# Macaron block: gated expert feed-forward, causal attention, second gated expert feed-forward

A Trainium2 kernel in raw Bass, and a series of changes to it. Each change is traced through the code, then its result is given.

Each engine runs its own program inside one `Block`, and counting semaphores order the engines' use of the buffers in SBUF and the eight PSUM banks. Both feed-forward halves (`ffn`) stream steps of expert and token block: the tensor engine fills `H_BANK`, the scalar engine applies the activation into `hid`, the tensor engine multiplies by `w2` into `Y_BANK`, and the vector engine adds the weighted result to `acc`. Attention is a software pipeline of periods built by `run_periods`: in period `c` the tensor engine scores head `c`, forms the scores for the row maxima of head `c + 2`, transposes the maxima of head `c + 1`, projects query and key of head `c + 3`, multiplies head `c - 1` by its values and projects finished head pairs. The first and last periods are unrolled, and the middle ones run four at a time in a `Fori` whose wait counts `cnt` forms from `it`. High and low half-precision parts of the operands keep the products close to single precision.

## The inputs

The reference program's inputs, by name, type and shape:

~~~text
L0_attn_x: float32 [2, 1024, 128]
L0_attn_Wq: float32 [16, 128, 64]
L0_attn_Wk: float32 [16, 128, 64]
L0_attn_Wv: float32 [16, 128, 64]
L0_attn_Wo: float32 [1024, 128]
L0_attn_gamma: float32 [128]
L0_attn_beta: float32 [128]
L0_ffn_shared_w1: float32 [512, 128]
L0_ffn_shared_b1: float32 [512]
L0_ffn_shared_w2: float32 [128, 512]
L0_ffn_shared_b2: float32 [128]
L0_ffn_router_w: float32 [8, 128]
L0_ffn_router_b: float32 [8]
L0_ffn_spec_w1: float32 [8, 512, 128]
L0_ffn_spec_b1: float32 [8, 512]
L0_ffn_spec_w2: float32 [8, 128, 512]
L0_ffn_spec_b2: float32 [8, 128]
~~~

## The kernel

This version passes the check below.

~~~python
import concourse.bass as bass
from concourse import mybir
from contextlib import ExitStack
def macaron_block_kernel(nc, x, w1s, w1e, w2s, w2e, b1s, b1e, b2s, b2e, rw, rb, wq, wk, wv, wo, gamma, beta, out):
    f32, f16, bf16 = mybir.dt.float32, mybir.dt.float16, mybir.dt.bfloat16
    ALU, ACT, AX = mybir.AluOpType, mybir.ActivationFunctionType, mybir.AxisListType
    P = 128
    D = x.shape[2]
    NT = x.shape[1]
    S = 1024
    NB = NT * P // S
    QT = S // P
    E = wq.shape[2]
    NH = wq.shape[1]
    NEX = w1e.shape[1] + 1
    F = w1e.shape[2]
    FC = F // P
    TB = 4
    NBLK = NT // TB
    BLK = TB * P
    EPS, EPS_Y = 1e-5, 1e-3
    W1_UP = 64.0
    WA_UP = 16.0
    M_UP = 64.0
    NEG = -1e30
    SCALE = float(E) ** -0.5
    NHEADS = NB * NH
    VW = E + 1
    PAIRS = NH * E // P
    KCH = [(j, P * j, 512 - P * j) for j in range(4)] + [(j, 512, 512) for j in range(4)] + \
          [(j, P * j, S - P * j) for j in range(4, QT)]
    NCH = len(KCH)
    POFF = [sum(c[2] for c in KCH[:k]) for k in range(NCH)]
    PW = sum(c[2] for c in KCH)
    KIDX = {(j, 0 if q0 < 512 else 1): k for k, (j, q0, n) in enumerate(KCH)}
    DIAG = [k for k, (j, q0, n) in enumerate(KCH) if q0 == P * j]
    QCH = [(i, 0, P * (i + 1)) for i in range(4)] + \
          [c for i in range(4, QT) for c in ((i, 0, 512), (i, 512, P * (i + 1) - 512))]
    assert len(QCH) == NCH
    BLOCKS = [(i, j) for i in range(QT) for j in range(i + 1)]
    BPS = len(BLOCKS) // NCH
    PROJ_SLOTS = {3: 0, 7: 1}
    T_SLOTS = {1: 0, 3: 1}
    WO_SLOTS = {5: 0, 7: 1}
    V_SLOT = 10
    ctx = ExitStack()
    with ctx:
        def sb(name, shape, dt=f32):
            return ctx.enter_context(nc.sbuf_tensor(name, shape, dt))
        def sem(name):
            return ctx.enter_context(nc.semaphore(name))
        bank = [ctx.enter_context(nc.psum_tensor(f"bank{i}", [P, 512], f32)) for i in range(8)]
        res = sb("res", [P, NT, D])
        acc = sb("acc", [P, NT, D])
        xn = sb("xn", [P, NT, D])
        xh = sb("xh", [P, NT * P], f16)
        xl = sb("xl", [P, NT * P], f16)
        stats = sb("stats", [P, NT, 6])
        mv = sb("mv", [P, NT, 2])
        veps = sb("veps", [P, NT])
        sd = sb("sd", [P, NT])
        rstd = sb("rstd", [P, NT])
        w1h = sb("w1h", [P, NEX * F], f16)
        w1l = sb("w1l", [P, NEX * F], f16)
        w2 = sb("w2", [P, NEX, FC, D])
        b1 = sb("b1", [P, NEX * FC])
        b2 = sb("b2", [NEX, D])
        rw_sb = sb("rw_sb", [P, NEX - 1])
        rb_sb = sb("rb_sb", [P, NEX - 1])
        wqk_h = sb("wqk_h", [P, NH * 2 * E], f16)
        wqk_l = sb("wqk_l", [P, NH * 2 * E], f16)
        wqk_h4, wqk_l4 = (w[:, :].rearrange("p (h i e) -> p h i e", i=2, h=NH) for w in (wqk_h, wqk_l))
        wv_h = sb("wv_h", [P, NH * E], f16)
        wv_l = sb("wv_l", [P, NH * E], f16)
        wo_sb = sb("wo_sb", [P, PAIRS, D])
        gam = sb("gam", [P, D])
        bet = sb("bet", [P, D])
        identf = sb("identf", [P, P])
        identh = sb("identh", [P, P], f16)
        identb = sb("identb", [P, P], bf16)
        tri = sb("tri", [P, P], bf16)
        rev = sb("rev", [P, NEX - 1])
        lg = sb("lg", [P, NT, NEX - 1])
        lg2 = sb("lg2", [P, NT, NEX - 1])
        pr = sb("pr", [P, NT, NEX - 1])
        rk = sb("rk", [P, NT, NEX - 1])
        sel = [sb(f"sel{i}", [P, NT, NEX - 1]) for i in range(2)]
        top = [sb(f"top{i}", [P, NT]) for i in range(2)]
        first = sb("first", [P, NT])
        comb = sb("comb", [P, NT, NEX])
        probs = [sb(f"probs{i}", [P, 2 * PW], f16) for i in range(2)]
        ph = [t[:, 0:PW] for t in probs]
        pl = [t[:, PW:2 * PW] for t in probs]
        NRING = 6
        p32 = [sb(f"p32_{i}", [P, 512]) for i in range(NRING)]
        hh = [sb(f"hh{i}", [P, S], f16) for i in range(2)]
        ll = [sb(f"ll{i}", [P, S], f16) for i in range(2)]
        qsks = sb("qsks", [P, 8 * S], f16)
        qs = [qsks[:, i * S:(i + 1) * S] for i in range(4)]
        ks = [qsks[:, (4 + i) * S:(5 + i) * S] for i in range(4)]
        qms = sb("qms", [E + 2, 4 * S], f16)
        qm = [qms[:, i * S:(i + 1) * S] for i in range(4)]
        km = [sb(f"km{i}", [E + 2, S], f16) for i in range(4)]
        vh = [sb(f"vh{i}", [P, QT, VW], f16) for i in range(4)]
        vl = [sb(f"vl{i}", [P, QT, E], f16) for i in range(4)]
        v32 = [sb(f"v32_{i}", [P, QT, E]) for i in range(2)]
        hpair = [sb(f"hpair{i}", [P, QT, 2 * E]) for i in range(NB)]
        hpT = [sb(f"hpT{i}", [P, BLK]) for i in range(2)]
        stage = probs[0][:, :].bitcast(f32)[:, 0:NEX * F]
        xT = probs[1][:, :].bitcast(f32)[:, 0:NT * P]
        hid = [qsks[:, :].bitcast(f32)[:, i * FC * BLK:(i + 1) * FC * BLK].rearrange("p (c n) -> p c n", c=FC)
               for i in range(2)]
        combT = qms[:, :].bitcast(f32)[0:NEX, :]
        mpart = sb("mpart", [P, QT, 2])
        negm = sb("negm", [P, QT])
        mhl = sb("mhl", [P, 2 * QT], f16)
        mrows = sb("mrows", [2 * QT, P], f16)
        rsum = sb("rsum", [P, 2, TB])
        S_BANK, A_BANK, O_BANK, J_BANK, V_BANK = bank[0:2], bank[2:4], bank[4:6], bank[6], bank[7]
        H_BANK, Y_BANK, R_BANK, T_BANK = bank[0:4], bank[4:6], bank[6], bank[6:8]
        x_in, rw_in, w1_in, w2_in, b_in, wa_in, wo_in = (sem(n) for n in
            ("x_in", "rw_in", "w1_in", "w2_in", "b_in", "wa_in", "wo_in"))
        w1s_in, out_done = sem("w1s_in"), sem("out_done")
        const_ready, whi_ready, wlo_ready = sem("const_ready"), sem("whi_ready"), sem("wlo_ready")
        zeroed = sem("zeroed")
        var_ready, sd_ready, xn_ready = sem("var_ready"), sem("sd_ready"), sem("xn_ready")
        xT_psum, xT_ready, xh_ready, xl_ready = sem("xT_psum"), sem("xT_ready"), sem("xh_ready"), sem("xl_ready")
        lg_psum, lgm_ready, pr_ready, comb_ready = sem("lg_psum"), sem("lgm_ready"), sem("pr_ready"), sem("comb_ready")
        h_psum, hid_ready, y_psum, acc_ready = sem("h_psum"), sem("hid_ready"), sem("y_psum"), sem("acc_ready")
        cT_psum, cT_ready, b2_psum, b2_added, res_ready = (sem(n) for n in
            ("cT_psum", "cT_ready", "b2_psum", "b2_added", "res_ready"))
        v_psum, v_ready = sem("v_psum"), sem("v_ready")
        proj_done, hi_ready, lo_ready, stack_in = sem("proj_done"), sem("hi_ready"), sem("lo_ready"), sem("stack_in")
        ph_ready, pl_ready, v32_ready, vl_ready = sem("ph_ready"), sem("pl_ready"), sem("v32_ready"), sem("vl_ready")
        aux_done, max_done, mhl_ready, mT_psum, mrows_ready, mrow_in = (sem(n) for n in
            ("aux_done", "max_done", "mhl_ready", "mT_psum", "mrows_ready", "mrow_in"))
        main_done, exp_done, mask_done, pv_done, norm_done = (sem(n) for n in
            ("main_done", "exp_done", "mask_done", "pv_done", "norm_done"))
        hT_psum, hT_ready, wo_psum, y_ready = sem("hT_psum"), sem("hT_ready"), sem("wo_psum"), sem("y_ready")
        dve_step, pool_step = sem("dve_step"), sem("pool_step")
        def head_of(it, c):
            return it * 2 + c // 2 if it is not None else c // 2
        def cnt(per, it, c, plus=0):
            return per * c + plus if it is None else it * (4 * per) + (per * c + plus)
        def wait_count(eng, s, v):
            if not isinstance(v, int) or v > 0:
                eng.wait_ge(s, v)
        def pair_cnt(per, it, c, plus=0):
            done = 2 * (c // 4) + (c % 2)
            return per * done + plus if it is None else it * (2 * per) + (per * done + plus)
        def ends_pair(n, it, c):
            return live(n, it, c) and n % 4 >= 2
        def live(n, it, c):
            return it is not None or 0 <= n < NHEADS
        FIRST = 2
        LAST = FIRST + (NHEADS - 3 - FIRST) // 4 * 4 - 1
        def run_periods(eng, period):
            for t in range(-3, FIRST):
                period(None, t)
            with eng.Fori(0, (LAST + 1 - FIRST) // 4) as it:
                for c in range(FIRST, FIRST + 4):
                    period(it, c)
            for t in range(LAST + 1, NHEADS + 2):
                period(None, t)
        block = ctx.enter_context(nc.Block())
        @block.sync
        def _(sp):
            sp.dma_start(res[:, :, :], x).then_inc(x_in, 16)
            sp.dma_start(rw_sb[:, :], rw).then_inc(rw_in, 16)
            sp.dma_start(rb_sb[:, :], rb.partition_broadcast(P)).then_inc(rw_in, 16)
            sp.dma_start(stage[:, 0:F], w1s).then_inc(w1s_in, 16)
            sp.dma_start(stage[:, F:], w1e.rearrange("p e f -> p (e f)")).then_inc(w1_in, 16)
            sp.dma_start(b1[:, 0:FC], b1s).then_inc(b_in, 16)
            sp.dma_start(b1[:, FC:], b1e.rearrange("p e f -> p (e f)")).then_inc(b_in, 16)
            sp.dma_start(b2[0:1, :], b2s).then_inc(b_in, 16)
            sp.dma_start(b2[1:NEX, :], b2e).then_inc(b_in, 16)
            sp.dma_start(w2[:, 0], w2s).then_inc(w2_in, 16)
            sp.dma_start(w2[:, 1:], w2e).then_inc(w2_in, 16)
            sp.dma_start(gam[:, :], gamma.partition_broadcast(P)).then_inc(wo_in, 16)
            sp.dma_start(bet[:, :], beta.partition_broadcast(P)).then_inc(wo_in, 16)
            sp.dma_start(wo_sb[:, :, :], wo).then_inc(wo_in, 16)
            sp.wait_ge(whi_ready, NEX)
            sp.wait_ge(wlo_ready, NEX)
            for i, w in enumerate((wq, wk, wv)):
                sp.dma_start(stage[:, i * NH * E:(i + 1) * NH * E], w.rearrange("p h e -> p (h e)")).then_inc(wa_in, 16)
            def period(it, c):
                if live(c + 1, it, c):
                    sp.wait_ge(mrows_ready, cnt(1, it, c, 2))
                    sp.dma_start(qm[(c + 1) % 4][E:E + 2, :].rearrange("r (i q) -> r i q", i=QT),
                                 mrows[:, :]).then_inc(mrow_in, 16)
                if live(c + 3, it, c):
                    b, r = (c + 3) % 4, (c + 3) % 2
                    wait_count(sp, main_done, cnt(NCH, it, c, 0))
                    wait_count(sp, stack_in, cnt(16 * 6, it, c, 3 * 16 * 6))
                    sp.wait_ge(hi_ready, cnt(2, it, c, 8))
                    sp.dma_start(qs[b][0:E, :], hh[r][0:E, :]).then_inc(stack_in, 16)
                    sp.dma_start(qm[b][0:E, :], hh[r][0:E, :]).then_inc(stack_in, 16)
                    sp.dma_start(ks[b][0:E, :], hh[r][E:P, :]).then_inc(stack_in, 16)
                    sp.dma_start(ks[b][E:P, :], hh[r][E:P, :]).then_inc(stack_in, 16)
                    sp.wait_ge(lo_ready, cnt(2, it, c, 8))
                    sp.dma_start(qs[b][E:P, :], ll[r][0:E, :]).then_inc(stack_in, 16)
                    sp.dma_start(km[b][0:E, :], ll[r][E:P, :]).then_inc(stack_in, 16)
            run_periods(sp, period)
            for g in range(NBLK):
                sp.wait_ge(res_ready, 2 * NBLK + g + 1)
                sp.dma_start(out[:, TB * g:TB * (g + 1), :], res[:, TB * g:TB * (g + 1), :]).then_inc(out_done, 16)
            sp.wait_ge(out_done, 16 * NBLK)
        @block.gpsimd
        def _(pool):
            steps = [0]
            def link(ins):
                steps[0] += 1
                ins.then_inc(pool_step, 1)
                pool.wait_ge(pool_step, steps[0])
            for t in (identf, identh, identb):
                link(nc.gpsimd.memset(t[:, :], 0.0))
                link(nc.gpsimd.affine_select(out=t[:, :], in_=t[:, :], compare_op=ALU.not_equal, fill=1.0, base=0,
                                             pattern=[[-1, P]], channel_multiplier=1))
            link(nc.gpsimd.memset(tri[:, :], 0.0))
            link(nc.gpsimd.affine_select(out=tri[:, :], in_=tri[:, :], compare_op=ALU.is_ge, fill=NEG, base=0,
                                         pattern=[[-1, P]], channel_multiplier=1))
            for e in range(NEX - 1):
                link(nc.gpsimd.memset(rev[:, e:e + 1], float(NEX - 1 - e)))
            for i in range(4):
                link(nc.gpsimd.memset(km[i][E:E + 2, :], M_UP))
            nc.gpsimd.memset(mpart[:, :, :], -3e38)
            nc.gpsimd.memset(comb[:, :, 0:1], 1.0)
            for i in range(4):
                nc.gpsimd.memset(vh[i][:, :, E:VW], 1.0)
            nc.gpsimd.memset(acc[:, :, :], 0.0).then_inc(const_ready, 1)
            def period(it, c):
                if live(c, it, c):
                    for k in DIAG:
                        pool.wait_ge(exp_done, cnt(NCH, it, c, k + 1))
                        pool.nop(nofuse=True)
                        d = p32[k % NRING][:, 0:P]
                        nc.gpsimd.affine_select(out=d, in_=d, compare_op=ALU.is_ge, fill=0.0, base=0,
                                                pattern=[[1, P]], channel_multiplier=-1).then_inc(mask_done, 1)
                if live(c + 1, it, c):
                    pool.wait_ge(v32_ready, cnt(1, it, c, 2))
                    nc.gpsimd.tensor_tensor(vl[(c + 1) % 4][:, :, :], v32[(c + 1) % 2][:, :, :],
                                            vh[(c + 1) % 4][:, :, 0:E], ALU.subtract).then_inc(vl_ready, 1)
            run_periods(pool, period)
            pool.wait_ge(xn_ready, 3 * NT)
            nc.gpsimd.memset(acc[:, :, :], 0.0).then_inc(zeroed, 1)
        @block.scalar
        def _(act):
            def root(u):
                act.wait_ge(var_ready, u + 1)
                nc.scalar.activation(sd[:, :], veps[:, :], ACT.Sqrt).then_inc(sd_ready, 1)
            def evacuate_transposes(v):
                for g in range(NBLK):
                    act.wait_ge(xT_psum, v * NBLK + g + 1)
                    nc.scalar.copy(xT[:, g * BLK:(g + 1) * BLK], T_BANK[g % 2][:, :]).then_inc(xT_ready, 1)
                    nc.scalar.copy(xh[:, g * BLK:(g + 1) * BLK], T_BANK[g % 2][:, :]).then_inc(xh_ready, 1)
            def ffn(f):
                act.wait_ge(lgm_ready, f + 1)
                nc.scalar.activation(pr[:, :, :], pr[:, :, :], ACT.Exp).then_inc(pr_ready, 1)
                def gelu_step(it, c):
                    e = c // NBLK if it is None else it + c // NBLK
                    for j in range(FC):
                        act.wait_ge(h_psum, cnt(FC, it, c, f * NEX * NBLK * FC + j + 1))
                        wait_count(act, y_psum, cnt(TB, it, c, TB * (f * NEX * NBLK - 1)))
                        act.nop(nofuse=True)
                        nc.scalar.activation(hid[c % 2][:, j, :], H_BANK[j][:, :], ACT.Gelu_apprx_tanh,
                                             bias=b1[:, bass.ds(e * FC + j, 1)],
                                             scale=1.0 / W1_UP).then_inc(hid_ready, 1)
                if f == 0:
                    act.wait_ge(b_in, 64)
                for s in range(3):
                    gelu_step(None, s)
                with act.Fori(0, NEX - 1) as it:
                    for c in range(3, 3 + NBLK):
                        gelu_step(it, c)
                for s in range(NBLK * (NEX - 1) + 3, NBLK * NEX):
                    gelu_step(None, s)
                for g in range(NBLK):
                    act.wait_ge(cT_psum, f * NBLK + g + 1)
                    nc.scalar.copy(combT[:, g * BLK:(g + 1) * BLK], T_BANK[g % 2][0:NEX, :]).then_inc(cT_ready, 1)
            for e in range(NEX):
                act.wait_ge(w1s_in if e == 0 else w1_in, 16)
                nc.scalar.mul(w1h[:, e * F:(e + 1) * F], stage[:, e * F:(e + 1) * F], W1_UP).then_inc(whi_ready, 1)
                if e == 0:
                    root(0)
                    evacuate_transposes(0)
            act.wait_ge(wa_in, 48)
            for i in range(2):
                src = stage[:, i * NH * E:(i + 1) * NH * E].rearrange("p (h e) -> p h e", e=E)
                nc.scalar.mul(wqk_h4[:, :, i, :], src, WA_UP).then_inc(whi_ready, 1)
            nc.scalar.mul(wv_h[:, :], stage[:, 2 * NH * E:3 * NH * E], WA_UP).then_inc(whi_ready, 1)
            ffn(0)
            root(1)
            evacuate_transposes(1)
            def period(it, c):
                for k in range(NCH):
                    if live(c, it, c):
                        j, q0, n = KCH[k]
                        act.wait_ge(main_done, cnt(NCH, it, c, k + 1))
                        wait_count(act, pl_ready, cnt(NCH, it, c, k + 1 - NRING))
                        nc.scalar.activation(p32[k % NRING][:, 0:n], S_BANK[k % 2][:, 0:n], ACT.Exp,
                                             scale=SCALE).then_inc(exp_done, 1)
                    k1, c1 = (k - 1) % NCH, c if k >= 1 else c - 1
                    if live(c1, it, c):
                        n = KCH[k1][2]
                        if k1 in DIAG:
                            act.wait_ge(mask_done, cnt(8, it, c1, DIAG.index(k1) + 1))
                        else:
                            act.wait_ge(exp_done, cnt(NCH, it, c1, k1 + 1))
                        if k1 == 0:
                            wait_count(act, pv_done, cnt(2, it, c, -2))
                        nc.scalar.copy(ph[c1 % 2][:, POFF[k1]:POFF[k1] + n], p32[k1 % NRING][:, 0:n]).then_inc(ph_ready, 1)
                    if k == 2 and live(c + 1, it, c):
                        act.wait_ge(mT_psum, cnt(1, it, c, 2))
                        wait_count(act, mrow_in, cnt(16, it, c, 16))
                        nc.scalar.copy(mrows[:, :], J_BANK[:, :].bitcast(f16)[0:2 * QT, 0:P]).then_inc(mrows_ready, 1)
                    if k - 1 in PROJ_SLOTS and live(c + 3, it, c):
                        g = PROJ_SLOTS[k - 1]
                        act.wait_ge(proj_done, cnt(2, it, c, 6 + g + 1))
                        if g == 0:
                            wait_count(act, stack_in, cnt(16 * 6, it, c, 2 * 16 * 6))
                        nc.scalar.mul(hh[(c + 3) % 2][:, 512 * g:512 * g + 512], J_BANK[:, :],
                                      1.0 / WA_UP).then_inc(hi_ready, 1)
                    if k in T_SLOTS and ends_pair(c - 2, it, c):
                        q = T_SLOTS[k]
                        act.wait_ge(hT_psum, pair_cnt(2, it, c - 2, q + 1))
                        nc.scalar.copy(hpT[q][:, :], V_BANK[:, :]).then_inc(hT_ready, 1)
                    if k == V_SLOT and live(c + 1, it, c):
                        act.wait_ge(v_psum, cnt(1, it, c, 2))
                        nc.scalar.mul(vh[(c + 1) % 4][:, :, 0:E], V_BANK[:, :].rearrange("p (t e) -> p t e", e=E),
                                      1.0 / WA_UP).then_inc(v_ready, 1)
                        wait_count(act, vl_ready, cnt(1, it, c, 0))
                        nc.scalar.mul(v32[(c + 1) % 2][:, :, :], V_BANK[:, :].rearrange("p (t e) -> p t e", e=E),
                                      1.0 / WA_UP).then_inc(v32_ready, 1)
            run_periods(act, period)
            root(2)
            root(3)
            evacuate_transposes(2)
            ffn(1)
        @block.vector
        def _(dve):
            steps = [0]
            def link(ins):
                steps[0] += 1
                ins.then_inc(dve_step, 1)
                dve.wait_ge(dve_step, steps[0])
            def norm(u, src, eps):
                for t in range(NT):
                    last = nc.vector.bn_stats(stats[:, t, :], src[:, t, :])
                link(last)
                for t in range(NT):
                    last = nc.vector.bn_aggr(mv[:, t, :], stats[:, t, :])
                link(last)
                nc.vector.tensor_scalar(veps[:, :], mv[:, :, 1], eps, None, ALU.add).then_inc(var_ready, 1)
                dve.wait_ge(sd_ready, u + 1)
                link(nc.vector.reciprocal(rstd[:, :], sd[:, :]))
                for t in range(NT):
                    nc.vector.tensor_scalar(xn[:, t, :], src[:, t, :], mv[:, t, 0:1], rstd[:, t:t + 1],
                                            ALU.subtract, ALU.mult).then_inc(xn_ready, 1)
            def low_parts(v):
                for g in range(NBLK):
                    dve.wait_ge(xh_ready, v * NBLK + g + 1)
                    cols = slice(g * BLK, (g + 1) * BLK)
                    nc.vector.tensor_tensor(xl[:, cols], xT[:, cols], xh[:, cols], ALU.subtract).then_inc(xl_ready, 1)
            def over(t):
                return t[:, :].unsqueeze(2).to_broadcast([P, NT, NEX - 1])
            def pick(i, src):
                link(nc.vector.tensor_reduce(top[i][:, :], src, AX.X, ALU.max))
                link(nc.vector.tensor_tensor(rk[:, :, :], src, over(top[i]), ALU.is_equal))
                rv = rev[:, :].unsqueeze(1).to_broadcast([P, NT, NEX - 1])
                link(nc.vector.tensor_tensor(rk[:, :, :], rk[:, :, :], rv, ALU.mult))
                link(nc.vector.tensor_reduce(first[:, :], rk[:, :, :], AX.X, ALU.max))
                link(nc.vector.tensor_tensor(sel[i][:, :, :], rk[:, :, :], over(first), ALU.is_equal))
            def router(f):
                dve.wait_ge(lg_psum, f + 1)
                rbv = rb_sb[:, :].unsqueeze(1).to_broadcast([P, NT, NEX - 1])
                link(nc.vector.tensor_tensor(lg[:, :, :], R_BANK[:, 0:NT * (NEX - 1)].rearrange("p (t e) -> p t e", t=NT),
                                             rbv, ALU.add))
                pick(0, lg[:, :, :])
                nc.vector.tensor_tensor(pr[:, :, :], lg[:, :, :], over(top[0]), ALU.subtract).then_inc(lgm_ready, 1)
                link(nc.vector.scalar_tensor_tensor(lg2[:, :, :].rearrange("p t e -> p (t e)"),
                                                    sel[0][:, :, :].rearrange("p t e -> p (t e)"), NEG,
                                                    lg[:, :, :].rearrange("p t e -> p (t e)"), ALU.mult, ALU.add))
                pick(1, lg2[:, :, :])
                link(nc.vector.tensor_tensor(sel[0][:, :, :], sel[0][:, :, :], sel[1][:, :, :], ALU.add))
                dve.wait_ge(pr_ready, f + 1)
                link(nc.vector.tensor_tensor(lg2[:, :, :], pr[:, :, :], sel[0][:, :, :], ALU.mult))
                link(nc.vector.tensor_reduce(first[:, :], lg2[:, :, :], AX.X, ALU.add))
                link(nc.vector.reciprocal(top[1][:, :], first[:, :]))
                nc.vector.tensor_tensor(comb[:, :, 1:NEX], lg2[:, :, :], over(top[1]), ALU.mult).then_inc(comb_ready, 1)
            def ffn(f):
                router(f)
                dve.wait_ge(comb_ready, f + 1)
                base = f * NEX * NBLK
                def combine_step(it, c):
                    e = c // NBLK if it is None else it + c // NBLK
                    for j in range(TB):
                        t = TB * (c % NBLK) + j
                        if j == 0:
                            dve.wait_ge(y_psum, cnt(TB, it, c, TB * (base + 1)))
                        if c >= NBLK:
                            dve.wait_ge(acc_ready, cnt(TB, it, c, TB * base + j + 1 - TB * NBLK))
                        nc.vector.scalar_tensor_tensor(acc[:, t, :], Y_BANK[c % 2][:, j * P:(j + 1) * P],
                                                       comb[:, t, bass.ds(e, 1)], acc[:, t, :],
                                                       ALU.mult, ALU.add).then_inc(acc_ready, 1)
                if f == 1:
                    dve.wait_ge(zeroed, 1)
                for s in range(NBLK):
                    combine_step(None, s)
                with dve.Fori(0, NEX - 1) as it:
                    for c in range(NBLK, 2 * NBLK):
                        combine_step(it, c)
                dve.wait_ge(acc_ready, TB * (base + NEX * NBLK))
                for g in range(NBLK):
                    dve.wait_ge(b2_psum, f * NBLK + g + 1)
                    av = acc[:, TB * g:TB * (g + 1), :].rearrange("p t d -> p (t d)")
                    rv = res[:, TB * g:TB * (g + 1), :].rearrange("p t d -> p (t d)")
                    ins = nc.vector.tensor_tensor(av, H_BANK[g][:, :], av, ALU.add)
                    ins.then_inc(b2_added, 1)
                    dve.wait_ge(b2_added, f * NBLK + g + 1)
                    ins = nc.vector.scalar_tensor_tensor(rv, av, 0.5, rv, ALU.mult, ALU.add)
                    ins.then_inc(res_ready, 1)
                dve.wait_ge(res_ready, (2 * f + 1) * NBLK)
            dve.wait_ge(const_ready, 1)
            dve.wait_ge(x_in, 16)
            norm(0, res, EPS)
            def split_w1(e):
                dve.wait_ge(whi_ready, e + 1)
                cols = slice(e * F, (e + 1) * F)
                nc.vector.scalar_tensor_tensor(w1l[:, cols], stage[:, cols], W1_UP, w1h[:, cols],
                                               ALU.mult, ALU.subtract).then_inc(wlo_ready, 1)
            split_w1(0)
            low_parts(0)
            dve.wait_ge(rw_in, 32)
            for e in range(1, NEX):
                split_w1(e)
            for i in range(2):
                dve.wait_ge(whi_ready, NEX + i + 1)
                src = stage[:, i * NH * E:(i + 1) * NH * E].rearrange("p (h e) -> p h e", e=E)
                nc.vector.scalar_tensor_tensor(wqk_l4[:, :, i, :], src, WA_UP, wqk_h4[:, :, i, :],
                                               ALU.mult, ALU.subtract).then_inc(wlo_ready, 1)
            dve.wait_ge(whi_ready, NEX + 3)
            nc.vector.scalar_tensor_tensor(wv_l[:, :], stage[:, 2 * NH * E:3 * NH * E], WA_UP, wv_h[:, :],
                                           ALU.mult, ALU.subtract).then_inc(wlo_ready, 1)
            ffn(0)
            norm(1, res, EPS)
            low_parts(1)
            dve.wait_ge(xn_ready, 2 * NT)
            nc.vector.tensor_copy(acc[:, :, :], xn[:, :, :]).then_inc(y_ready, 1)
            def period(it, c):
                for k in range(NCH):
                    if live(c + 2, it, c):
                        i, k0, n = QCH[k]
                        dve.wait_ge(aux_done, cnt(NCH, it, c, 2 * NCH + k + 1))
                        if k == 0:
                            wait_count(dve, mhl_ready, cnt(3, it, c, 4))
                        nc.vector.tensor_reduce(mpart[:, i, k0 // 512:k0 // 512 + 1], A_BANK[k % 2][:, 0:n], AX.X,
                                                ALU.max).then_inc(max_done, 1)
                    if k - 1 in PROJ_SLOTS and live(c + 3, it, c):
                        g, r = PROJ_SLOTS[k - 1], (c + 3) % 2
                        cols = slice(512 * g, 512 * g + 512)
                        dve.wait_ge(hi_ready, cnt(2, it, c, 6 + g + 1))
                        if g == 0:
                            wait_count(dve, stack_in, cnt(16 * 6, it, c, 2 * 16 * 6))
                        nc.vector.scalar_tensor_tensor(ll[r][:, cols], J_BANK[:, :], 1.0 / WA_UP, hh[r][:, cols],
                                                       ALU.mult, ALU.subtract).then_inc(lo_ready, 1)
                    k2, c2 = (k - 2) % NCH, c if k >= 2 else c - 1
                    if live(c2, it, c):
                        n = KCH[k2][2]
                        dve.wait_ge(ph_ready, cnt(NCH, it, c2, k2 + 1))
                        nc.vector.tensor_tensor(pl[c2 % 2][:, POFF[k2]:POFF[k2] + n], p32[k2 % NRING][:, 0:n],
                                                ph[c2 % 2][:, POFF[k2]:POFF[k2] + n], ALU.subtract).then_inc(pl_ready, 1)
                    if k in (4, 11) and live(c - 1, it, c):
                        q = k // 11
                        dve.wait_ge(pv_done, cnt(2, it, c, -2 + q + 1))
                        o = O_BANK[q][:, 0:TB * VW].rearrange("p (i e) -> p i e", e=VW)
                        nc.vector.reciprocal(rsum[:, q, :], o[:, :, E]).then_inc(norm_done, 1)
                        dve.wait_ge(norm_done, cnt(4, it, c, -4 + 2 * q + 1))
                        half = slice(E * ((c - 1) // 2 % 2), E * ((c - 1) // 2 % 2) + E)
                        nc.vector.tensor_tensor(hpair[(c - 1) % 2][:, TB * q:TB * (q + 1), half], o[:, :, 0:E],
                                                rsum[:, q, :].unsqueeze(2).to_broadcast([P, TB, E]),
                                                ALU.mult).then_inc(norm_done, 1)
                    if k in WO_SLOTS and ends_pair(c - 2, it, c):
                        q = WO_SLOTS[k]
                        dve.wait_ge(wo_psum, pair_cnt(2, it, c - 2, q + 1))
                        dve.wait_ge(y_ready, pair_cnt(2, it, c - 2, q + 1))
                        t0 = QT * (c % 2) + TB * q
                        yv = acc[:, t0:t0 + TB, :].rearrange("p t d -> p (t d)")
                        nc.vector.tensor_tensor(yv, V_BANK[:, :], yv, ALU.add).then_inc(y_ready, 1)
                if live(c + 2, it, c):
                    dve.wait_ge(max_done, cnt(NCH, it, c, 3 * NCH))
                    wait_count(dve, mT_psum, cnt(1, it, c, 2))
                    nc.vector.tensor_reduce(negm[:, :], mpart[:, :, :], AX.X, ALU.max, negate=True).then_inc(mhl_ready, 1)
                    dve.wait_ge(mhl_ready, cnt(3, it, c, 7))
                    nc.vector.tensor_scalar(mhl[:, 0:QT], negm[:, :], 1.0 / M_UP, None, ALU.mult).then_inc(mhl_ready, 1)
                    dve.wait_ge(mhl_ready, cnt(3, it, c, 8))
                    nc.vector.scalar_tensor_tensor(mhl[:, QT:2 * QT], negm[:, :], 1.0 / M_UP, mhl[:, 0:QT],
                                                   ALU.mult, ALU.subtract).then_inc(mhl_ready, 1)
            run_periods(dve, period)
            dve.wait_ge(y_ready, NHEADS + 1)
            norm(2, acc, EPS_Y)
            dve.wait_ge(xn_ready, 3 * NT)
            dve.wait_ge(wo_in, 48)
            for t in range(NT):
                last = nc.vector.tensor_tensor(xn[:, t, :], xn[:, t, :], gam[:, :], ALU.mult)
            link(last)
            for t in range(NT):
                last = nc.vector.tensor_tensor(xn[:, t, :], xn[:, t, :], bet[:, :], ALU.add)
            link(last)
            for t in range(NT):
                last = nc.vector.tensor_tensor(res[:, t, :], res[:, t, :], xn[:, t, :], ALU.add)
                if t % TB == TB - 1:
                    last.then_inc(res_ready, 1)
            dve.wait_ge(res_ready, 2 * NBLK)
            norm(3, res, EPS)
            low_parts(2)
            ffn(1)
        @block.tensor
        def _(pe):
            def transposes(v, u):
                for g in range(NBLK):
                    if g >= 2:
                        pe.wait_ge(xh_ready, v * NBLK + g - 1)
                    for j in range(TB):
                        t = TB * g + j
                        pe.wait_ge(xn_ready, u * NT + t + 1)
                        last = nc.tensor.transpose(T_BANK[g % 2][:, j * P:(j + 1) * P], xn[:, t, :], identf[:, :])
                    last.then_inc(xT_psum, 1)
            def ffn(f, v):
                base = f * NEX * NBLK
                pe.wait_ge(xT_ready, (v + 1) * NBLK)
                pe.wait_ge(xh_ready, (v + 1) * NBLK)
                for t in range(NT):
                    last = nc.tensor.matmul(R_BANK[:, t * (NEX - 1):(t + 1) * (NEX - 1)], xT[:, t * P:(t + 1) * P],
                                            rw_sb[:, :], start=True, stop=True)
                last.then_inc(lg_psum, 1)
                def up(it, c, j):
                    e = c // NBLK if it is None else it + c // NBLK
                    wait_count(pe, hid_ready, cnt(FC, it, c, FC * (base - 1) + j + 1))
                    tok = slice((c % NBLK) * BLK, (c % NBLK + 1) * BLK)
                    wcol = bass.ds(e * F + j * P, P)
                    nc.tensor.matmul(H_BANK[j][:, :], w1h[:, wcol], xh[:, tok], start=True, stop=False)
                    nc.tensor.matmul(H_BANK[j][:, :], w1h[:, wcol], xl[:, tok], start=False, stop=False)
                    nc.tensor.matmul(H_BANK[j][:, :], w1l[:, wcol], xh[:, tok], start=False,
                                     stop=True).then_inc(h_psum, 1)
                def down(it, c, j):
                    e = c // NBLK if it is None else it + c // NBLK
                    if j == 0:
                        wait_count(pe, acc_ready, cnt(TB, it, c, TB * (base - 1)))
                        pe.wait_ge(hid_ready, cnt(FC, it, c, FC * (base + 1)))
                    for k in range(FC):
                        last = nc.tensor.matmul(Y_BANK[c % 2][:, j * P:(j + 1) * P], hid[c % 2][:, k, j * P:(j + 1) * P],
                                                w2[:, bass.ds(e, 1), k, :], start=(k == 0), stop=(k == FC - 1))
                    last.then_inc(y_psum, 1)
                pe.wait_ge(xl_ready, (v + 1) * NBLK)
                if f == 0:
                    pe.wait_ge(wlo_ready, NEX)
                    pe.wait_ge(w2_in, 32)
                for j in range(FC):
                    up(None, 0, j)
                for s in (1, 2):
                    for j in range(FC):
                        up(None, s, j)
                        down(None, s - 1, j)
                with pe.Fori(0, NEX - 1) as it:
                    for c in range(3, 3 + NBLK):
                        for j in range(FC):
                            up(it, c, j)
                            down(it, c - 1, j)
                for s in range(NBLK * (NEX - 1) + 3, NBLK * NEX):
                    for j in range(FC):
                        up(None, s, j)
                        down(None, s - 1, j)
                for j in range(TB):
                    down(None, NBLK * NEX - 1, j)
                pe.wait_ge(comb_ready, f + 1)
                if f == 0:
                    pe.wait_ge(b_in, 64)
                for g in range(NBLK):
                    if g >= 2:
                        pe.wait_ge(cT_ready, f * NBLK + g - 1)
                    for j in range(TB):
                        last = nc.tensor.transpose(T_BANK[g % 2][0:NEX, j * P:(j + 1) * P], comb[:, TB * g + j, :], identf[:, :])
                    last.then_inc(cT_psum, 1)
                pe.wait_ge(hid_ready, FC * (base + NEX * NBLK))
                for g in range(NBLK):
                    pe.wait_ge(cT_ready, f * NBLK + g + 1)
                    for j in range(TB):
                        t = TB * g + j
                        last = nc.tensor.matmul(H_BANK[g][:, j * P:(j + 1) * P], combT[:, t * P:(t + 1) * P], b2[:, :],
                                                start=True, stop=True)
                    last.then_inc(b2_psum, 1)
            pe.wait_ge(const_ready, 1)
            pe.wait_ge(rw_in, 32)
            transposes(0, 0)
            ffn(0, 0)
            transposes(1, 1)
            pe.wait_ge(xl_ready, 2 * NBLK)
            pe.wait_ge(wlo_ready, NEX + 3)
            pe.wait_ge(b2_added, NBLK)
            pe.wait_ge(wo_in, 48)
            def period(it, c):
                m = c - 1
                waited = set()
                for k in range(NCH):
                    if live(c, it, c):
                        j, q0, n = KCH[k]
                        b = c % 4
                        if k == 0:
                            pe.wait_ge(stack_in, cnt(16 * 6, it, c, 16 * 6))
                            pe.wait_ge(mrow_in, cnt(16, it, c, 16))
                        wait_count(pe, exp_done, cnt(NCH, it, c, k - 1))
                        dst, keys = S_BANK[k % 2][:, 0:n], slice(j * P, (j + 1) * P)
                        nc.tensor.matmul(dst, ks[b][:, keys], qs[b][:, q0:q0 + n], start=True, stop=False)
                        nc.tensor.matmul(dst, km[b][:, keys], qm[b][:, q0:q0 + n], start=False,
                                         stop=True).then_inc(main_done, 1)
                    if live(c + 2, it, c):
                        i, k0, n = QCH[k]
                        b = (c + 2) % 4
                        if k == 0:
                            pe.wait_ge(stack_in, cnt(16 * 6, it, c, 3 * 16 * 6))
                        wait_count(pe, max_done, cnt(NCH, it, c, 2 * NCH + k - 1))
                        diag = k0 + n == P * (i + 1)
                        last = nc.tensor.matmul(A_BANK[k % 2][:, 0:n], qs[b][:, i * P:(i + 1) * P], ks[b][:, k0:k0 + n],
                                                start=True, stop=not diag)
                        if diag:
                            last = nc.tensor.matmul(A_BANK[k % 2][:, n - P:n], identb[:, :], tri[:, :],
                                                    start=False, stop=True)
                        last.then_inc(aux_done, 1)
                    if k == 1 and live(c + 1, it, c):
                        v = cnt(2, it, c, 6)
                        pe.wait_ge(lo_ready, min(v, 2 * NHEADS) if it is None else v)
                        pe.wait_ge(mhl_ready, cnt(3, it, c, 6))
                        nc.tensor.transpose(J_BANK[:, :].bitcast(f16)[0:2 * QT, 0:P], mhl[:, :],
                                            identh[:, :]).then_inc(mT_psum, 1)
                    if k in PROJ_SLOTS and live(c + 3, it, c):
                        g = PROJ_SLOTS[k]
                        wait_count(pe, lo_ready, cnt(2, it, c, 6 + g))
                        if g == 0:
                            wait_count(pe, mrows_ready, cnt(1, it, c, 2))
                        wcol = bass.ds(head_of(it, c + 3) * P, P)
                        t0 = ((c + 3) % 2) * S + 512 * g
                        nc.tensor.matmul(J_BANK[:, :], wqk_h[:, wcol], xh[:, t0:t0 + 512], start=True, stop=False)
                        nc.tensor.matmul(J_BANK[:, :], wqk_h[:, wcol], xl[:, t0:t0 + 512], start=False, stop=False)
                        nc.tensor.matmul(J_BANK[:, :], wqk_l[:, wcol], xh[:, t0:t0 + 512], start=False,
                                         stop=True).then_inc(proj_done, 1)
                    if k in T_SLOTS and ends_pair(c - 2, it, c):
                        q = T_SLOTS[k]
                        if q == 0:
                            pe.wait_ge(norm_done, cnt(4, it, c, -4))
                            v = cnt(1, it, c, 1)
                            pe.wait_ge(v32_ready, min(v, NHEADS) if it is None else v)
                        else:
                            pe.wait_ge(hT_ready, pair_cnt(2, it, c - 2, 1))
                        for j in range(TB):
                            last = nc.tensor.transpose(V_BANK[:, j * P:(j + 1) * P], hpair[c % 2][:, TB * q + j, :],
                                                       identf[:, :])
                        last.then_inc(hT_psum, 1)
                    if k in WO_SLOTS and ends_pair(c - 2, it, c):
                        q = WO_SLOTS[k]
                        pe.wait_ge(hT_ready, pair_cnt(2, it, c - 2, 2))
                        if q == 1:
                            pe.wait_ge(y_ready, pair_cnt(2, it, c - 2, 2))
                        pair = (c - 2) // 4 if it is None else it + (c - 2) // 4
                        for j in range(TB):
                            last = nc.tensor.matmul(V_BANK[:, j * P:(j + 1) * P], hpT[q][:, j * P:(j + 1) * P],
                                                    wo_sb[:, bass.ds(pair, 1), :], start=True, stop=True)
                        last.then_inc(wo_psum, 1)
                    if k == V_SLOT and live(c + 1, it, c):
                        if ends_pair(c - 2, it, c):
                            pe.wait_ge(y_ready, pair_cnt(2, it, c - 2, 3))
                        wait_count(pe, v32_ready, cnt(1, it, c, 1))
                        wv = bass.ds(head_of(it, c + 1) * E, E)
                        for j in range(QT):
                            tok = slice(((c + 1) % 2) * S + j * P, ((c + 1) % 2) * S + (j + 1) * P)
                            dst = V_BANK[:, j * E:(j + 1) * E]
                            nc.tensor.matmul(dst, xh[:, tok], wv_h[:, wv], start=True, stop=False)
                            nc.tensor.matmul(dst, xh[:, tok], wv_l[:, wv], start=False, stop=False)
                            last = nc.tensor.matmul(dst, xl[:, tok], wv_h[:, wv], start=False, stop=True)
                        last.then_inc(v_psum, 1)
                    if live(m, it, c):
                        for i, j in BLOCKS[BPS * k:BPS * (k + 1)]:
                            q = i // TB
                            if (i, j) == (0, 0):
                                pe.wait_ge(vl_ready, cnt(1, it, c, 0))
                            if j == 0 and i % TB == 0:
                                wait_count(pe, norm_done, cnt(4, it, c, -8 + 2 * q + 2))
                            ch = KIDX[(j, q)]
                            if ch not in waited:
                                pe.wait_ge(pl_ready, cnt(NCH, it, c, -NCH + ch + 1))
                            waited.add(ch)
                            cols = slice(POFF[ch] + i * P - KCH[ch][1], POFF[ch] + i * P - KCH[ch][1] + P)
                            o = O_BANK[q][:, (i % TB) * VW:(i % TB + 1) * VW]
                            nc.tensor.matmul(o, ph[m % 2][:, cols], vh[m % 4][:, j, :], start=(j == 0), stop=False)
                            nc.tensor.matmul(o[:, 0:E], ph[m % 2][:, cols], vl[m % 4][:, j, :], start=False, stop=False)
                            last = nc.tensor.matmul(o, pl[m % 2][:, cols], vh[m % 4][:, j, :], start=False, stop=(j == i))
                            if i == j and i % TB == TB - 1:
                                last.then_inc(pv_done, 1)
            run_periods(pe, period)
            transposes(2, 3)
            ffn(1, 2)
def kernel(L0_attn_x, L0_attn_Wq, L0_attn_Wk, L0_attn_Wv, L0_attn_Wo, L0_attn_gamma, L0_attn_beta,
           L0_ffn_shared_w1, L0_ffn_shared_b1, L0_ffn_shared_w2, L0_ffn_shared_b2, L0_ffn_router_w, L0_ffn_router_b,
           L0_ffn_spec_w1, L0_ffn_spec_b1, L0_ffn_spec_w2, L0_ffn_spec_b2):
    import numpy as np
    import concourse.bacc as bacc
    from concourse.bass_utils import run_bass_kernel_spmd
    P = 128
    B, S, D = L0_attn_x.shape
    NEX, F, _ = L0_ffn_spec_w1.shape
    NT, FC = B * S // P, F // P
    laid = {
        "x": L0_attn_x.reshape(NT, P, D).transpose(1, 0, 2),
        "w1s": L0_ffn_shared_w1.T,
        "w1e": L0_ffn_spec_w1.transpose(2, 0, 1),
        "w2s": L0_ffn_shared_w2.T.reshape(FC, P, D).transpose(1, 0, 2),
        "w2e": L0_ffn_spec_w2.transpose(2, 0, 1).reshape(FC, P, NEX, D).transpose(1, 2, 0, 3),
        "b1s": L0_ffn_shared_b1.reshape(FC, P).T,
        "b1e": L0_ffn_spec_b1.reshape(NEX, FC, P).transpose(2, 0, 1),
        "b2s": L0_ffn_shared_b2.reshape(1, D),
        "b2e": L0_ffn_spec_b2,
        "rw": L0_ffn_router_w.T,
        "rb": L0_ffn_router_b,
        "wq": L0_attn_Wq.transpose(1, 0, 2),
        "wk": L0_attn_Wk.transpose(1, 0, 2),
        "wv": L0_attn_Wv.transpose(1, 0, 2),
        "wo": L0_attn_Wo.reshape(-1, P, D).transpose(1, 0, 2),
        "gamma": L0_attn_gamma,
        "beta": L0_attn_beta,
    }
    nc = bacc.Bacc("TRN2", target_bir_lowering=False, num_devices=1)
    arrays = {n: np.ascontiguousarray(a) for n, a in laid.items()}
    args = [nc.dram_tensor(n, a.shape, mybir.dt.from_np(a.dtype), kind="ExternalInput").ap() for n, a in arrays.items()]
    out = nc.dram_tensor("out", (P, NT, D), mybir.dt.float32, kind="ExternalOutput").ap()
    nc.disable_value_cache = True
    macaron_block_kernel(nc, *args, out)
    r = run_bass_kernel_spmd(nc, [arrays], core_ids=[0])
    y = r.results[0]["out"]
    return y.transpose(1, 0, 2).reshape(B, S, D)
~~~

## The check

Each version is built for the chip and then run in the instruction-level simulator with its race detector on. The run must end, and the outputs must be finite and agree with the reference within bounds. A version can fail by a data race (a PSUM bank conflict among them), a semaphore race, a deadlock, NaN or inf, wrong values, a read of memory that it has not written, or a refusal by the build. The simulator fills memory that was never written with NaN and refuses most reads of bytes that still belong to an earlier tile.

## Change 1, to the kernel above

~~~diff
--- before.py
+++ after.py
@@ -1,6 +1,6 @@
 import concourse.bass as bass
 from concourse import mybir
-from contextlib import ExitStack
+from contextlib import ExitStack, contextmanager
 def macaron_block_kernel(nc, x, w1s, w1e, w2s, w2e, b1s, b1e, b2s, b2e, rw, rb, wq, wk, wv, wo, gamma, beta, out):
     f32, f16, bf16 = mybir.dt.float32, mybir.dt.float16, mybir.dt.bfloat16
     ALU, ACT, AX = mybir.AluOpType, mybir.ActivationFunctionType, mybir.AxisListType
@@ -34,12 +34,17 @@
     PW = sum(c[2] for c in KCH)
     KIDX = {(j, 0 if q0 < 512 else 1): k for k, (j, q0, n) in enumerate(KCH)}
     DIAG = [k for k, (j, q0, n) in enumerate(KCH) if q0 == P * j]
-    QCH = [(i, 0, P * (i + 1)) for i in range(4)] + \
-          [c for i in range(4, QT) for c in ((i, 0, 512), (i, 512, P * (i + 1) - 512))]
-    assert len(QCH) == NCH
+    by_width = {}
+    for ch in [(i, 0, P * (i + 1)) for i in range(4)] + \
+            [c for i in range(4, QT) for c in ((i, 0, 512), (i, 512, P * (i + 1) - 512))]:
+        by_width.setdefault(ch[2], []).append(ch)
+    QCH = [by_width[n].pop() for n in (512, 512, 384, 256, 512, 512, 128, 256, 512, 384, 512, 128)]
+    assert len(QCH) == NCH and not any(by_width.values())
     BLOCKS = [(i, j) for i in range(QT) for j in range(i + 1)]
     BPS = len(BLOCKS) // NCH
-    PROJ_SLOTS = {3: 0, 7: 1}
+    POOL_LO = [4, 6]
+    MT_SLOT = 6
+    PROJ_SLOTS = {0: 0, 3: 1}
     T_SLOTS = {1: 0, 3: 1}
     WO_SLOTS = {5: 0, 7: 1}
     V_SLOT = 10
~~~

The change reorders the chunks of `QCH` by width, moves the two projection slots in `PROJ_SLOTS` from 3 and 7 to 0 and 3, and adds some unused names. Two things are to be checked: whether the `mrows_ready` count that the tensor engine awaits before the first projection can be reached by then, and whether the reordered `QCH` still fills every needed column of `mpart` exactly once.

`cnt(1, it, c, 2)` is `c + 2`, so in periods -3 and -2 `wait_count` issues nothing for `mrows_ready`, and at `c` = -1 the first projection awaits 1. Only the scalar engine raises `mrows_ready`, at `k == 2`, behind `mT_psum` at 1, which the tensor engine raises at `k == 1` of that same period. With `PROJ_SLOTS = {0: 0, 3: 1}` the wait stands at `k` = 0, in front of that transpose.

The scalar engine meets its own projection read at `k` = 1 and awaits `proj_done` at 2 * (-1) + 7 = 5. Periods -3 and -2 gave 4, and the fifth belongs to the projection behind the tensor engine's wait. `mrows_ready` stays at 0, each engine waits for the other, and the sync engine's copy from `mrows` waits with them.

The chunks of `QCH` have six widths of 512 and two each of 384, 256 and 128, as the list names them, so each is popped once. Matmul and reduction share the index `k`, and `i` with `k0 // 512` is unique to a chunk. `mpart` is filled correctly; the first place alone stops the program.

Verdict: it deadlocks.

Result: the version deadlocked.

~~~text
DeadlockException: Deadlock detected!
simulate(): machine quiescent with 15 timeline(s) still parked — deadlock:
  Core 0: PE waits for ACT, ACT waits for PE.
  The program has branches, so an instruction said to be still to come may never run.
  Core 0: PE is stuck at I-7261 (Matmult, kernel.py:647): mrows_ready (Sem147) is 0 and must be >= 1. ACT I-1302 (TensorCopy, kernel.py:320) would add 1, but comes 2 instructions after I-1299, where ACT is stuck; 11 more instructions would add to it.
  Core 0: ACT is stuck at I-1299 (EventSemaphore, just before kernel.py:326): proj_done (Sem135) is 4 and must be >= 5. PE I-7263 (Matmult, kernel.py:649) would add 1, but comes 2 instructions after I-7261, where PE is stuck; 19 more instructions would add to it.
[cut]
~~~

## Change 2, to the kernel above

This one passes the check and is taken as given; a later change starts from it.

~~~diff
--- before.py
+++ after.py
@@ -1,6 +1,6 @@
 import concourse.bass as bass
 from concourse import mybir
-from contextlib import ExitStack
+from contextlib import ExitStack, contextmanager
 def macaron_block_kernel(nc, x, w1s, w1e, w2s, w2e, b1s, b1e, b2s, b2e, rw, rb, wq, wk, wv, wo, gamma, beta, out):
     f32, f16, bf16 = mybir.dt.float32, mybir.dt.float16, mybir.dt.bfloat16
     ALU, ACT, AX = mybir.AluOpType, mybir.ActivationFunctionType, mybir.AxisListType
@@ -39,10 +39,16 @@
     assert len(QCH) == NCH
     BLOCKS = [(i, j) for i in range(QT) for j in range(i + 1)]
     BPS = len(BLOCKS) // NCH
-    PROJ_SLOTS = {3: 0, 7: 1}
+    PROJ_SLOTS = {2: 0, 5: 1}
     T_SLOTS = {1: 0, 3: 1}
     WO_SLOTS = {5: 0, 7: 1}
     V_SLOT = 10
+    nc.disable_value_cache = True
+    @contextmanager
+    def kept_addresses():
+        nc.disable_value_cache = False
+        yield
+        nc.disable_value_cache = True
     ctx = ExitStack()
     with ctx:
         def sb(name, shape, dt=f32):
@@ -538,10 +544,11 @@
                     wait_count(pe, hid_ready, cnt(FC, it, c, FC * (base - 1) + j + 1))
                     tok = slice((c % NBLK) * BLK, (c % NBLK + 1) * BLK)
                     wcol = bass.ds(e * F + j * P, P)
-                    nc.tensor.matmul(H_BANK[j][:, :], w1h[:, wcol], xh[:, tok], start=True, stop=False)
-                    nc.tensor.matmul(H_BANK[j][:, :], w1h[:, wcol], xl[:, tok], start=False, stop=False)
-                    nc.tensor.matmul(H_BANK[j][:, :], w1l[:, wcol], xh[:, tok], start=False,
-                                     stop=True).then_inc(h_psum, 1)
+                    with kept_addresses():
+                        nc.tensor.matmul(H_BANK[j][:, :], w1h[:, wcol], xh[:, tok], start=True, stop=False)
+                        nc.tensor.matmul(H_BANK[j][:, :], w1h[:, wcol], xl[:, tok], start=False, stop=False)
+                        nc.tensor.matmul(H_BANK[j][:, :], w1l[:, wcol], xh[:, tok], start=False,
+                                         stop=True).then_inc(h_psum, 1)
                 def down(it, c, j):
                     e = c // NBLK if it is None else it + c // NBLK
                     if j == 0:
@@ -661,21 +668,23 @@
                         if q == 1:
                             pe.wait_ge(y_ready, pair_cnt(2, it, c - 2, 2))
                         pair = (c - 2) // 4 if it is None else it + (c - 2) // 4
-                        for j in range(TB):
-                            last = nc.tensor.matmul(V_BANK[:, j * P:(j + 1) * P], hpT[q][:, j * P:(j + 1) * P],
-                                                    wo_sb[:, bass.ds(pair, 1), :], start=True, stop=True)
+                        with kept_addresses():
+                            for j in range(TB):
+                                last = nc.tensor.matmul(V_BANK[:, j * P:(j + 1) * P], hpT[q][:, j * P:(j + 1) * P],
+                                                        wo_sb[:, bass.ds(pair, 1), :], start=True, stop=True)
                         last.then_inc(wo_psum, 1)
                     if k == V_SLOT and live(c + 1, it, c):
                         if ends_pair(c - 2, it, c):
                             pe.wait_ge(y_ready, pair_cnt(2, it, c - 2, 3))
                         wait_count(pe, v32_ready, cnt(1, it, c, 1))
                         wv = bass.ds(head_of(it, c + 1) * E, E)
-                        for j in range(QT):
-                            tok = slice(((c + 1) % 2) * S + j * P, ((c + 1) % 2) * S + (j + 1) * P)
-                            dst = V_BANK[:, j * E:(j + 1) * E]
-                            nc.tensor.matmul(dst, xh[:, tok], wv_h[:, wv], start=True, stop=False)
-                            nc.tensor.matmul(dst, xh[:, tok], wv_l[:, wv], start=False, stop=False)
-                            last = nc.tensor.matmul(dst, xl[:, tok], wv_h[:, wv], start=False, stop=True)
+                        with kept_addresses():
+                            for j in range(QT):
+                                tok = slice(((c + 1) % 2) * S + j * P, ((c + 1) % 2) * S + (j + 1) * P)
+                                dst = V_BANK[:, j * E:(j + 1) * E]
+                                nc.tensor.matmul(dst, xh[:, tok], wv_h[:, wv], start=True, stop=False)
+                                nc.tensor.matmul(dst, xh[:, tok], wv_l[:, wv], start=False, stop=False)
+                                last = nc.tensor.matmul(dst, xl[:, tok], wv_h[:, wv], start=False, stop=True)
                         last.then_inc(v_psum, 1)
                     if live(m, it, c):
                         for i, j in BLOCKS[BPS * k:BPS * (k + 1)]:
@@ -731,7 +740,6 @@
     arrays = {n: np.ascontiguousarray(a) for n, a in laid.items()}
     args = [nc.dram_tensor(n, a.shape, mybir.dt.from_np(a.dtype), kind="ExternalInput").ap() for n, a in arrays.items()]
     out = nc.dram_tensor("out", (P, NT, D), mybir.dt.float32, kind="ExternalOutput").ap()
-    nc.disable_value_cache = True
     macaron_block_kernel(nc, *args, out)
     r = run_bass_kernel_spmd(nc, [arrays], core_ids=[0])
     y = r.results[0]["out"]
~~~

## Change 3, on top of change 2

This one passes the check and is taken as given; a later change starts from it.

~~~diff
--- before.py
+++ after.py
@@ -554,9 +554,10 @@
                     if j == 0:
                         wait_count(pe, acc_ready, cnt(TB, it, c, TB * (base - 1)))
                         pe.wait_ge(hid_ready, cnt(FC, it, c, FC * (base + 1)))
-                    for k in range(FC):
-                        last = nc.tensor.matmul(Y_BANK[c % 2][:, j * P:(j + 1) * P], hid[c % 2][:, k, j * P:(j + 1) * P],
-                                                w2[:, bass.ds(e, 1), k, :], start=(k == 0), stop=(k == FC - 1))
+                    with kept_addresses():
+                        for k in range(FC):
+                            last = nc.tensor.matmul(Y_BANK[c % 2][:, j * P:(j + 1) * P], hid[c % 2][:, k, j * P:(j + 1) * P],
+                                                    w2[:, bass.ds(e, 1), k, :], start=(k == 0), stop=(k == FC - 1))
                     last.then_inc(y_psum, 1)
                 pe.wait_ge(xl_ready, (v + 1) * NBLK)
                 if f == 0:
~~~

## Change 4, on top of change 3

~~~diff
--- before.py
+++ after.py
@@ -544,11 +544,10 @@
                     wait_count(pe, hid_ready, cnt(FC, it, c, FC * (base - 1) + j + 1))
                     tok = slice((c % NBLK) * BLK, (c % NBLK + 1) * BLK)
                     wcol = bass.ds(e * F + j * P, P)
-                    with kept_addresses():
-                        nc.tensor.matmul(H_BANK[j][:, :], w1h[:, wcol], xh[:, tok], start=True, stop=False)
-                        nc.tensor.matmul(H_BANK[j][:, :], w1h[:, wcol], xl[:, tok], start=False, stop=False)
-                        nc.tensor.matmul(H_BANK[j][:, :], w1l[:, wcol], xh[:, tok], start=False,
-                                         stop=True).then_inc(h_psum, 1)
+                    nc.tensor.matmul(H_BANK[j][:, :], w1h[:, wcol], xh[:, tok], start=True, stop=False)
+                    nc.tensor.matmul(H_BANK[j][:, :], w1h[:, wcol], xl[:, tok], start=False, stop=False)
+                    nc.tensor.matmul(H_BANK[j][:, :], w1l[:, wcol], xh[:, tok], start=False,
+                                     stop=True).then_inc(h_psum, 1)
                 def down(it, c, j):
                     e = c // NBLK if it is None else it + c // NBLK
                     if j == 0:
@@ -647,10 +646,11 @@
                             wait_count(pe, mrows_ready, cnt(1, it, c, 2))
                         wcol = bass.ds(head_of(it, c + 3) * P, P)
                         t0 = ((c + 3) % 2) * S + 512 * g
-                        nc.tensor.matmul(J_BANK[:, :], wqk_h[:, wcol], xh[:, t0:t0 + 512], start=True, stop=False)
-                        nc.tensor.matmul(J_BANK[:, :], wqk_h[:, wcol], xl[:, t0:t0 + 512], start=False, stop=False)
-                        nc.tensor.matmul(J_BANK[:, :], wqk_l[:, wcol], xh[:, t0:t0 + 512], start=False,
-                                         stop=True).then_inc(proj_done, 1)
+                        with kept_addresses():
+                            nc.tensor.matmul(J_BANK[:, :], wqk_h[:, wcol], xh[:, t0:t0 + 512], start=True, stop=False)
+                            nc.tensor.matmul(J_BANK[:, :], wqk_h[:, wcol], xl[:, t0:t0 + 512], start=False, stop=False)
+                            nc.tensor.matmul(J_BANK[:, :], wqk_l[:, wcol], xh[:, t0:t0 + 512], start=False,
+                                             stop=True).then_inc(proj_done, 1)
                     if k in T_SLOTS and ends_pair(c - 2, it, c):
                         q = T_SLOTS[k]
                         if q == 0:
~~~

The change takes the `up` matmuls out of `kept_addresses` and puts the three projection matmuls into `J_BANK` inside it. Two things are to be checked: whether the tensor engine's registers hold all the addresses kept in the attention loop at once, and whether the kept `wcol` for `wqk_h` and `wqk_l` matches `head_of(it, c + 3)` in every pass.

After the diff the attention body keeps six addresses for `wqk_h` and `wqk_l` (three heads, two tensors), six for `wv_h` and `wv_l` in the same way, and one for `wo_sb`, since `pair` is `it` at `c` = 4 and 5. That is thirteen. The feed-forward body of the passing version it starts from keeps sixteen for `up` and eight for `down`, twenty-four on the same engine, and here only the eight remain. `up` forms its address again for each matmul, with the same `wcol` and the same increment of `h_psum`. The engine thus holds fewer kept addresses in either loop than in that feed-forward body.

Period `4 * it + c` projects head `(4 * it + c + 3) // 2`, which is `it * 2 + (c + 3) // 2`: `2 * it` plus 2, 3, 3, 4 for `c` = 2 to 5. Equal indices share an address, unequal ones are separate expressions. The operations that form them stand inside the `Fori` body before the first use, and no line in that body rewrites the register behind `it`, so every trip's `wcol` follows its own `it`.

Verdict: it passes the check.

Result: the version passed the check.

## Change 5, to the kernel above

~~~diff
--- before.py
+++ after.py
@@ -634,11 +634,11 @@
                                             identh[:, :]).then_inc(mT_psum, 1)
                     if k in PROJ_SLOTS and live(c + 3, it, c):
                         g = PROJ_SLOTS[k]
-                        wait_count(pe, lo_ready, cnt(2, it, c, 6 + g))
+                        wait_count(pe, lo_ready, cnt(4, it, c, 12 + g))
                         if g == 0:
                             wait_count(pe, mrows_ready, cnt(1, it, c, 2))
-                        wcol = bass.ds(head_of(it, c + 3) * P, P)
-                        t0 = ((c + 3) % 2) * S + 512 * g
+                        wcol = bass.ds(head_of(it, c + 3) * P + (g // 2) * NH * P, P)
+                        t0 = ((c + 3) % 2) * S + 512 * (g % 2)
                         nc.tensor.matmul(J_BANK[:, :], wqk_h[:, wcol], xh[:, t0:t0 + 512], start=True, stop=False)
                         nc.tensor.matmul(J_BANK[:, :], wqk_h[:, wcol], xl[:, t0:t0 + 512], start=False, stop=False)
                         nc.tensor.matmul(J_BANK[:, :], wqk_l[:, wcol], xh[:, t0:t0 + 512], start=False,
@@ -648,7 +648,7 @@
                         if q == 0:
                             pe.wait_ge(norm_done, cnt(4, it, c, -4))
                             v = cnt(1, it, c, 1)
-                            pe.wait_ge(v32_ready, min(v, NHEADS) if it is None else v)
+                            pe.wait_ge(v_ready, min(v, NHEADS) if it is None else v)
                         else:
                             pe.wait_ge(hT_ready, pair_cnt(2, it, c - 2, 1))
                         for j in range(TB):
@@ -659,7 +659,7 @@
                         q = WO_SLOTS[k]
                         pe.wait_ge(hT_ready, pair_cnt(2, it, c - 2, 2))
                         if q == 1:
-                            pe.wait_ge(y_ready, pair_cnt(2, it, c - 2, 2))
+                            pe.wait_ge(y_ready, pair_cnt(2, it, c - 2, 1))
                         pair = (c - 2) // 4 if it is None else it + (c - 2) // 4
                         for j in range(TB):
                             last = nc.tensor.matmul(V_BANK[:, j * P:(j + 1) * P], hpT[q][:, j * P:(j + 1) * P],
~~~

The change alters the `lo_ready` count before each projection, adds `g` terms to its addresses, waits on `v_ready` instead of `v32_ready` before the head transposes, and lowers one `y_ready` count. Two things are to be checked: whether `V_BANK` is overwritten only after its scalar and vector readers finish, and whether `lo_ready` reaches each awaited count from increments that do not depend on that wait.

The scalar engine reads `V_BANK` into `vh`, then into `v32`. The first head transposes now await `v_ready` in place of `v32_ready`, yet `k` = 1 also awaits `exp_done` at `12c`, raised behind the `v32` copy on a queue that the Trainium skill's PSUM page calls strict FIFO. The vector read is not covered: the lowered `pair_cnt(2, it, c - 2, 1)` is met before the `q == 0` add has read `V_BANK`, so the `q == 1` matmuls can overwrite it. This fault first arises at `c` = 4.

`lo_ready` rises twice per period from `c` = -3. The new count `4c + 12 + g` is 0 and 1 in period -3, and 4 for `g` = 0 at `c` = -2, where only 2 increments exist. The third needs `hi_ready` at 3, which needs `proj_done` at 3, which comes from the projection behind the tensor engine's wait. The vector engine stops too, at `aux_done` 5, a matmul of `k` = 4 behind that wait at `k` = 3. With `g` 0 or 1, `g // 2` and `g % 2` change no address. The circle closes in period -2, before any `V_BANK` overlap.

Verdict: it deadlocks.

Result: the version deadlocked.

~~~text
DeadlockException: Deadlock detected!
simulate(): machine quiescent with 56 timeline(s) still parked — deadlock:
  core 0 I-1295: parked on SemWait { wait: SyncWait { sync_type: semaphore, id: 135, ant_name: Some("proj_done"), wait_mode: sem_ge_imm, wait_value: Some(3), wait_reg: None }, receive_overhead_ns: 8 }
  core 0 I-1297: parked on DeviceAcquire { device: Engine { engine: Activation, component: WAIT_STAGE }, role: OTHER, parts: DeviceParts { mask: 65535, mode: 0 } }
  core 0 I-1299: parked on DeviceAcquire { device: Engine { engine: Activation, component: WAIT_STAGE }, role: OTHER, parts: DeviceParts { mask: 65535, mode: 0 } }
  core 0 I-1301: parked on DeviceAcquire { device: Engine { engine: Activation, component: WAIT_STAGE }, role: OTHER, parts: DeviceParts { mask: 65535, mode: 0 } }
[cut]
~~~
